# Gate projections and their Silu evacuations moved one trip later in the attention pipeline of the TensorE and ScalarE streams

A Trainium2 kernel in raw Bass, reviewed for correctness before it was run.

## The reference

~~~python
import numpy as np
import jax
import jax.numpy as jnp
def _softmax(x, axis=-1):
    return jax.nn.softmax(x, axis=axis)
def _gelu(x):
    return jax.nn.gelu(x, approximate=True)
def _silu(x):
    return jax.nn.silu(x)
def _sigmoid(x):
    return jax.nn.sigmoid(x)
def _layernorm(x, axis=-1, eps=1e-05):
    m = jnp.mean(x, axis=axis, keepdims=True)
    v = jnp.var(x, axis=axis, keepdims=True)
    return (x - m) / jnp.sqrt(v + eps)
def _scatter_add(tgt, idx, src, axis=0):
    return tgt.at[idx].add(src)
def _segment_sum(src, seg, n):
    return jax.ops.segment_sum(src, seg, n)
kernel_name = 'mk_macaron_d1_jaxref_r8_1f7a91'
def setup_inputs(seed: int=0):
    np.random.seed(seed)
    _w = jnp.asarray
    def _L0_attn_setup():
        import jax, jax.numpy as jnp
        import numpy as np
        B, L, D = (2, 256, 128)
        K, M, A = (32, 4, 4)
        H = D // K
        CK = 4
        TOTAL = 2 * D + K
        def _glorot(k, shape):
            lim = np.sqrt(6.0 / (shape[0] + shape[1]))
            return jax.random.uniform(k, shape, jnp.float32, -lim, lim)
        key = jax.random.key(seed)
        ks = jax.random.split(key, 8)
        grid = np.linspace(-np.pi / 3, np.pi / 3, M, dtype=np.float32)
        theta = np.tile(grid.reshape(1, 1, 1, 1, M), (1, 1, K, H, 1)).astype(np.float32)
        dr = np.geomspace(0.001, 0.1, K - A).astype(np.float32)
        ar = np.geomspace(0.01, 0.1, A).astype(np.float32)
        return {'x': jax.random.normal(ks[0], (B, L, D), jnp.float32), 'in_proj_w': _glorot(ks[1], (D, TOTAL)), 'conv_w': jax.random.normal(ks[2], (CK, 1, TOTAL), jnp.float32) * 0.1, 'conv_b': jnp.zeros((TOTAL,), jnp.float32), 'theta': jnp.asarray(theta), 'decay_slopes': jnp.asarray(np.log(np.exp(dr) - 1.0)), 'anchor_slopes': jnp.asarray(np.log(np.exp(ar) - 1.0)), 'score_scale': jnp.ones((K,), jnp.float32), 'deriv_logits': jnp.asarray([5.0, 0.0, 0.0], jnp.float32), 'norm_scale': jnp.ones((2 * H * M,), jnp.float32), 'W_re': _glorot(ks[3], (H * M, H)), 'W_im': _glorot(ks[4], (H * M, H)), 'out_proj_w': _glorot(ks[5], (D, D))}
    _L0_attn_in = _L0_attn_setup()
    def _L0_ffn_setup():
        import jax, jax.numpy as jnp
        import numpy as np
        B, S, D, H, E = (4, 256, 128, 512, 8)
        key = jax.random.key(seed)
        ks = jax.random.split(key, 8)
        s_d = 1.0 / np.sqrt(D)
        s_h = 1.0 / np.sqrt(H)
        return {'x': jax.random.normal(ks[0], (B, S, D), dtype=jnp.float32), 'gate_w': jax.random.uniform(ks[1], (E, D), jnp.float32, -s_d, s_d), 'gate_b': jax.random.uniform(ks[2], (E,), jnp.float32, -s_d, s_d), 'w1': jax.random.uniform(ks[3], (E, H, D), jnp.float32, -s_d, s_d), 'b1': jax.random.uniform(ks[4], (E, H), jnp.float32, -s_d, s_d), 'w2': jax.random.uniform(ks[5], (E, D, H), jnp.float32, -s_h, s_h), 'b2': jax.random.uniform(ks[6], (E, D), jnp.float32, -s_h, s_h)}
    _L0_ffn_in = _L0_ffn_setup()
    _d = {'L0_attn_x': _L0_attn_in['x'], 'L0_attn_in_proj_w': _L0_attn_in['in_proj_w'], 'L0_attn_conv_w': _L0_attn_in['conv_w'], 'L0_attn_conv_b': _L0_attn_in['conv_b'], 'L0_attn_theta': _L0_attn_in['theta'], 'L0_attn_decay_slopes': _L0_attn_in['decay_slopes'], 'L0_attn_anchor_slopes': _L0_attn_in['anchor_slopes'], 'L0_attn_score_scale': _L0_attn_in['score_scale'], 'L0_attn_deriv_logits': _L0_attn_in['deriv_logits'], 'L0_attn_norm_scale': _L0_attn_in['norm_scale'], 'L0_attn_W_re': _L0_attn_in['W_re'], 'L0_attn_W_im': _L0_attn_in['W_im'], 'L0_attn_out_proj_w': _L0_attn_in['out_proj_w'], 'L0_ffn_gate_w': _L0_ffn_in['gate_w'], 'L0_ffn_gate_b': _L0_ffn_in['gate_b'], 'L0_ffn_w1': _L0_ffn_in['w1'], 'L0_ffn_b1': _L0_ffn_in['b1'], 'L0_ffn_w2': _L0_ffn_in['w2'], 'L0_ffn_b2': _L0_ffn_in['b2']}
    _x0 = _d['L0_attn_x']
    _d['L0_attn_x'] = jax.random.normal(jax.random.fold_in(jax.random.key(seed), 1), (1, 2048, 128), dtype=_x0.dtype)
    del _x0
    return _d
def reference(L0_attn_x, L0_attn_in_proj_w, L0_attn_conv_w, L0_attn_conv_b, L0_attn_theta, L0_attn_decay_slopes, L0_attn_anchor_slopes, L0_attn_score_scale, L0_attn_deriv_logits, L0_attn_norm_scale, L0_attn_W_re, L0_attn_W_im, L0_attn_out_proj_w, L0_ffn_gate_w, L0_ffn_gate_b, L0_ffn_w1, L0_ffn_b1, L0_ffn_w2, L0_ffn_b2):
    def _L0_attn_ref(x, in_proj_w, conv_w, conv_b, theta, decay_slopes, anchor_slopes, score_scale, deriv_logits, norm_scale, W_re, W_im, out_proj_w):
        import jax, jax.numpy as jnp
        import numpy as np
        B, L, D = (2, 256, 128)
        K, M, A = (32, 4, 4)
        H = D // K
        CK = 4
        TOTAL = 2 * D + K
        def _glorot(k, shape):
            lim = np.sqrt(6.0 / (shape[0] + shape[1]))
            return jax.random.uniform(k, shape, jnp.float32, -lim, lim)
        b, l, d = x.shape
        z = x @ in_proj_w
        zp = jnp.pad(z, ((0, 0), (CK - 1, 0), (0, 0)))
        z = jax.lax.conv_general_dilated(zp, conv_w, (1,), 'VALID', dimension_numbers=('NWC', 'WIO', 'NWC'), feature_group_count=TOTAL) + conv_b
        x_val = z[..., :D].reshape(b, l, K, H)
        x_gate = jax.nn.silu(z[..., D:2 * D])
        s_raw = z[..., -K:].reshape(b, l, K, 1)
        pos = jnp.arange(l, dtype=jnp.float32)
        d_slopes = jax.nn.softplus(decay_slopes).reshape(1, 1, K - A, 1)
        dist_d = jnp.maximum(jnp.float32(l - 1) - pos, 0.0)[None, :, None, None]
        w_decay = jnp.exp(-d_slopes * dist_d)
        a_slopes = jax.nn.softplus(anchor_slopes).reshape(1, 1, A, 1)
        w_anchor = jnp.exp(-a_slopes * pos[None, :, None, None])
        time_weight = jnp.concatenate([w_decay, w_anchor], axis=2)
        p = jnp.exp(jnp.clip(score_scale[None, None, :, None] * s_raw, -20.0, 20.0))
        x5 = x_val[..., None]
        phi = x5 * theta
        cos_b, sin_b = (jnp.cos(phi), jnp.sin(phi))
        w = jax.nn.softmax(deriv_logits)
        poly = w[0] + w[1] * x5 - w[2] * jnp.square(x5)
        re_m = poly * cos_b
        im_m = poly * sin_b
        p_w = (p * time_weight)[..., None]
        flat = (b, l, K * H * M)
        merged = jnp.concatenate([(p_w * re_m).reshape(flat), (p_w * im_m).reshape(flat), jnp.broadcast_to(p_w, (b, l, K, H, M)).reshape(flat)], axis=-1)
        num_re, num_im, den = jnp.split(jnp.cumsum(merged, axis=1), 3, axis=-1)
        inv_den = 1.0 / jnp.maximum(den, jnp.float32(0.0001))
        re = (num_re * inv_den).reshape(b, l, K, H * M)
        im = (num_im * inv_den).reshape(b, l, K, H * M)
        mean_sq = (jnp.sum(jnp.square(re), -1) + jnp.sum(jnp.square(im), -1)) / (2.0 * H * M)
        rs = jax.lax.rsqrt(mean_sq[..., None] + 1e-05)
        y = re * rs * norm_scale[:H * M] @ W_re + im * rs * norm_scale[H * M:] @ W_im
        y = y.reshape(b, l, D)
        return y * x_gate @ out_proj_w
    def _L0_ffn_ref(x, gate_w, gate_b, w1, b1, w2, b2):
        import jax, jax.numpy as jnp
        import numpy as np
        B, S, D, H, E = (4, 256, 128, 512, 8)
        b, s, d = x.shape
        xf = x.reshape(-1, d)
        logits = xf @ gate_w.T + gate_b
        top1 = jnp.argmax(logits, axis=-1)
        out = jnp.zeros_like(xf)
        n_experts = w1.shape[0]
        for e in range(n_experts):
            h = jax.nn.relu(xf @ w1[e].T + b1[e])
            y = h @ w2[e].T + b2[e]
            out = out + jnp.where((top1 == e)[:, None], y, jnp.zeros((), y.dtype))
        return out.reshape(b, s, d)
    x = L0_attn_x
    x = x + 0.5 * _L0_ffn_ref(_layernorm(x, axis=-1), L0_ffn_gate_w, L0_ffn_gate_b, L0_ffn_w1, L0_ffn_b1, L0_ffn_w2, L0_ffn_b2)
    x = x + _L0_attn_ref(_layernorm(x, axis=-1), L0_attn_in_proj_w, L0_attn_conv_w, L0_attn_conv_b, L0_attn_theta, L0_attn_decay_slopes, L0_attn_anchor_slopes, L0_attn_score_scale, L0_attn_deriv_logits, L0_attn_norm_scale, L0_attn_W_re, L0_attn_W_im, L0_attn_out_proj_w)
    x = x + 0.5 * _L0_ffn_ref(_layernorm(x, axis=-1), L0_ffn_gate_w, L0_ffn_gate_b, L0_ffn_w1, L0_ffn_b1, L0_ffn_w2, L0_ffn_b2)
    return x
_drawn_inputs = setup_inputs
def setup_inputs(seed=0):
    import zlib
    import numpy as np
    out = dict(_drawn_inputs(seed))
    spreads = {'L0_attn_conv_b': (0.0, 0.1),
     'L0_attn_score_scale': (1.0, 0.6),
     'L0_attn_norm_scale': (1.0, 0.2)}
    factors = {'L0_attn_theta': 3.816, 'L0_attn_anchor_slopes': 64.0, 'L0_attn_W_im': 3.269}
    for name, (base, spread) in spreads.items():
        noise = np.random.default_rng([zlib.crc32(name.encode()), seed]).standard_normal(out[name].shape)
        drawn = base * np.exp(spread * noise) if base else spread * noise
        out[name] = jnp.asarray(drawn.astype(out[name].dtype))
    for name, factor in factors.items():
        out[name] = (out[name] * factor).astype(out[name].dtype)
    return out
~~~

## The kernel before

This version passed the check below.

Parts that the change does not touch are left out, as marked.

~~~python
from contextlib import ExitStack
import numpy as np
import concourse.bass as bass
from concourse import mybir
F32 = mybir.dt.float32
BF16 = mybir.dt.bfloat16
I32 = mybir.dt.int32
ALU = mybir.AluOpType
ACT = mybir.ActivationFunctionType
AX = mybir.AxisListType
P = 128
L = 2048
D = 128
NT = L // P
GT = 4
NG = NT // GT
CH = GT * P
E = 8
HID = 512
HC = HID // P
NBLK = NT + E - 1
RING = 6
LEAD = 3
TURNS = (NBLK - LEAD) // RING
TAIL = LEAD + TURNS * RING
K = 32
H = D // K
M = 4
ACT_M = (2, 0, 0, 2)
A = 4
CK = 4
PAD = CK - 1
TOTAL = 2 * D + K
V_TILES = (3, 2, 3, 2)
EPS = 1e-5
ROUND = 12582912.0
ROUND_POS = 8388608.0
TWO_PI = float(np.nextafter(np.float32(2 * np.pi), np.float32(0)))
RSQRT_SEED = float(0x5F3759DF)
S_DIV = 1.0 / (2.0 * H * M)
# ... lines 41 to 51 left out
def build(nc, x, gate_w, gate_b, w1, b1, w2, b2, in_w, conv_w, conv_b, theta, score_par, deriv,
          norm_scale, w_reim, out_w, out):
    with ExitStack() as ctx:
        def sb(name, shape, dt=F32):
            return ctx.enter_context(nc.sbuf_tensor(name, shape, dt))
        def pb(name, shape=(P, 512), dt=F32):
            return ctx.enter_context(nc.psum_tensor(name, list(shape), dt))
        def sem(name):
            return ctx.enter_context(nc.semaphore(name))
        pairs = nc.dram_tensor("pairs", (L, 2 * D), F32, kind="Internal").ap()
        x1_rows = nc.dram_tensor("x1_rows", (L, D), F32, kind="Internal").ap()
# ... lines 63 to 153 left out
        INV = p_c[:, 0:2 * NBLK].rearrange("p (i b) -> p i b", b=NBLK)
# ... lines 155 to 158 left out
        LOG = p_a[:, 0:P].rearrange("p (n e) -> p n e", e=E)
        RANK = p_m[:, P:2 * P].rearrange("p (e n) -> p e n", e=E)
        TOT = p_m[:, 2 * P:3 * P].rearrange("p (e n) -> p e n", e=E)
        BEFORE = p_m[:, 0:1]
        SQS = p_m[:, 3 * P:4 * P]
# ... lines 164 to 244 left out
        N_SMALL = 12 * 16
# ... lines 246 to 401 left out
                    steps.then(g_.tensor_tensor(sq[:, i:i + 2, :], sq[:, i:i + 2, :], sq[:, i + 2:i + 4, :], ALU.add))
                    g_.tensor_tensor(sq[:, i, :], sq[:, i, :], sq[:, i + 1, :], ALU.add).then_inc(sqs_ready, 1)
            token_blocks(0)
            pool.wait_ge(s_b, 32)
            g_.tensor_scalar(b2_sb[:, :, :], b2_sb[:, :, :], 0.5, 0.0, ALU.mult, ALU.add).then_inc(b2_ready, 1)
            blocks(0)
            phases(0)
            phases(1)
            imag(0)
            phases(2)
            imag(1)
            for c in range(NG):
                add_squares(c)
                if c + 3 < NG:
                    phases(c + 3)
                if c + 2 < NG:
                    imag(c + 2)
            token_blocks(1)
            blocks(1)
            pool.wait_ge(s_scat, 16 * 2 * NBLK)
        @block.scalar
        def _(act):
            steps = Steps(act, act_step)
            def normalise(f):
                act.wait_ge(rstd_ready, f + 1)
                if f:
                    act.wait_ge(xt_done, NG)
                    act.wait_ge(s_pairs, 16 * 2 * NG)
                for g in range(NG):
                    for n in range(GT * g + V_TILES[g], GT * (g + 1)):
                        nc.scalar.activation(xn[:, n, :], xr[:, n, :], ACT.Identity, scale=ln[:, 6, n:n + 1],
                                             bias=ln[:, 3, n:n + 1]).then_inc(xna_ready, 1)
            def expand_rs(c):
                act.wait_ge(root_ready, 2 + c + 1)
                if c >= 1:
                    act.wait_ge(rsp_done, c)
                nc.scalar.copy(rs[:, :, :, :].rearrange("p n k h -> p (n k) h"),
                               nw[:, 1, 0:P].rearrange("p (m a) -> p m a", a=1).broadcast_to([P, P, H])).then_inc(rs_ready, 1)
            def normalise_group(g):
                act.wait_ge(rstd_ready, 3 + g)
                act.wait_ge(xt_done, 2 * NG)
                for n in range(GT):
                    nc.scalar.activation(xn[:, GT * g + n, :], xr[:, GT * g + n, :], ACT.Identity, scale=nw[:, 1, P + n:P + n + 1],
                                         bias=ln[:, 3, n:n + 1]).then_inc(xna_ready, 1)
            def to_free(q):
                g = q % NG
                act.wait_ge(xt_done, q + 1)
                nc.scalar.copy(xT[:, PAD + CH * g:PAD + CH * (g + 1)], p_turned(q)[:, :]).then_inc(xT_ready, 1)
            normalise(0)
            to_free(0)
            to_free(1)
            act.wait_ge(pre_dve, 1)
            nc.scalar.activation(ln1[:, 1:2], ln1[:, 0:1], ACT.Exp, scale=-1.0).then_inc(pre_act, 1)
            act.wait_ge(pre_dve, 2)
            nc.scalar.activation(dl_sb[:, :], dl_sb[:, :], ACT.Exp).then_inc(pre_act, 1)
            to_free(2)
            to_free(3)
            act.wait_ge(pre_dve, 3)
            nc.scalar.activation(tw[:, :], pos[:, :], ACT.Exp, scale=ln1[:, 0:1]).then_inc(pre_act, 1)
            def blocks(f):
                b0 = NBLK * f
                def copy_x(b, r):
                    act.wait_ge(tx_done, b + b0 + 1)
                    if isinstance(b, int) and r + b0 >= 2:
                        act.wait_ge(h_done, b + b0 - 1)
                    nc.scalar.copy(xsT[:, r % 2, :], p_xs[r % 2][:, 0:P]).then_inc(xsT_ready, 1)
                def copy_w1(b, r):
                    e = act.value_load(exp_i[0:1, bass.ds(b, 1)], min_val=0, max_val=E - 1)
                    if isinstance(b, int) and r + b0 >= 2:
                        act.wait_ge(h_done, b + b0 - 1)
                    nc.scalar.copy(w1_now[:, r % 2, :], w1_sb[:, bass.ds(e, 1), :].rearrange("p a h -> p (a h)")).then_inc(w1_ready, 1)
                act.wait_ge(tok_ready, f + 1)
                if f == 0:
                    act.wait_ge(s_w1, 16)
                copy_w1(0, 0)
                copy_x(0, 0)
                copy_w1(1, 1)
                copy_x(1, 1)
                for b in range(LEAD):
                    copy_x(b + 2, b + 2)
                    copy_w1(b + 2, b + 2)
                with act.Fori(0, TURNS) as t:
                    for r in range(LEAD, LEAD + RING):
                        copy_x(t * RING + (r + 2), r + 2)
                        copy_w1(t * RING + (r + 2), r + 2)
            def values(c):
                act.wait_ge(zv_done, c + 1)
                if c >= 2:
                    act.wait_ge(poly_ready, c - 1)
                    act.wait_ge(ua_ready, sum(ACT_M[:c - 1]))
                nc.scalar.activation(val[:, c % 2, :], p_a[:, :], ACT.Identity, bias=cbv_sb[:, 0:1]).then_inc(val_ready, 1)
            def score_copy():
                act.wait_ge(s_done, 1)
                nc.scalar.copy(zs[:, 0:PAD], p_y[:, 0:PAD]).then_inc(zs_ready, 1)
                nc.scalar.copy(zs[:, PAD:PAD + CH], p_x[:, :]).then_inc(zs_ready, 1)
            def score_exp():
                act.wait_ge(sx_ready, 1)
                nc.scalar.activation(sx[:, :], sx[:, :], ACT.Exp).then_inc(ex_ready, 1)
            def gates(c):
                act.wait_ge(zg_done, c + 1)
                nc.scalar.activation(gate[:, c, :], p_b[:, :], ACT.Silu, bias=cbv_sb[:, 1:2]).then_inc(gate_ready, 1)
            def phases(c):
                if not ACT_M[c]:
                    return
                act.wait_ge(val_ready, c + 1)
                if c >= 1:
                    act.wait_ge(r_ready, c)
                act.wait_ge(th_ready, 1)
                for m in range(M - ACT_M[c], M):
                    nc.scalar.activation(ub[:, m, :], val[:, c % 2, :], ACT.Identity, scale=th_sb[:, m:m + 1]).then_inc(ua_ready, 1)
            def round_phase(c):
                act.wait_ge(u_ready, M * (c + 1) - sum(ACT_M[:c + 1]))
                act.wait_ge(ua_ready, sum(ACT_M[:c + 1]))
                if c >= 1:
                    act.wait_ge(sin_ready, c)
                nc.scalar.activation(vb[:, :, :], ub[:, :, :], ACT.Identity, bias=round_c[:, :]).then_inc(v_ready, 1)
            def trig(c):
                act.wait_ge(r_ready, c + 1)
                if c >= 2:
                    act.wait_ge(re_sums, M * (c - 1))
                nc.scalar.activation(cs[:, c % 2, :, :], vb[:, :, :], ACT.Abs).then_inc(abs_ready, 1)
                if c >= 1:
                    act.wait_ge(im_ready, c)
                nc.scalar.activation(sn[:, :, :], vb[:, :, :], ACT.Sin, scale=-TWO_PI).then_inc(sin_ready, 1)
                act.wait_ge(abs_ready, c + 1)
                nc.scalar.activation(cs[:, c % 2, :, :], cs[:, c % 2, :, :], ACT.Sin, scale=-TWO_PI, bias=half_pi[:, :]).then_inc(cos_ready, 1)
            def den_squares():
                act.wait_ge(den_ready, 1)
                nc.scalar.activation(den[:, :], den[:, :], ACT.Square, scale=float(np.sqrt(EPS / S_DIV))).then_inc(den2_ready, 1)
            def squares(c):
                if c >= 1:
                    act.wait_ge(sq_done, c)
                act.wait_ge(re_sums, M * (c + 1))
                nc.scalar.activation(sq[:, 0:M, :], num[:, 0:M, :], ACT.Square).then_inc(sq_ready, 1)
                act.wait_ge(im_sums, M * (c + 1))
                nc.scalar.activation(sq[:, M:2 * M, :], num[:, M:2 * M, :], ACT.Square).then_inc(sq_ready, 1)
            blocks(0)
            normalise(1)
            to_free(NG)
            to_free(NG + 1)
            values(0)
            score_copy()
            phases(0)
            round_phase(0)
            score_exp()
            values(1)
            gates(0)
            trig(0)
            phases(1)
            round_phase(1)
            den_squares()
            values(2)
            for c in range(NG):
                if c + 1 < NG:
                    trig(c + 1)
                if c + 3 < NG:
                    values(c + 3)
                if c + 2 < NG:
                    phases(c + 2)
                    round_phase(c + 2)
                if c + 1 < NG:
                    gates(c + 1)
                squares(c)
                if c >= 1:
                    expand_rs(c - 1)
                if c in (2, 3):
                    normalise_group(c - 2)
                    to_free(2 * NG + c - 2)
            expand_rs(NG - 1)
            normalise_group(NG - 2)
            to_free(3 * NG - 2)
            to_free(3 * NG - 1)
            blocks(1)
        @block.tensor
        def _(pe):
            mm = nc.tensor.matmul
            pe.wait_ge(const_ready, 1)
            def keep_warm(n):
                ones = ones_b[:, :].rearrange("p (a n) -> p a n", a=1).broadcast_to([P, GT, P])
                for _ in range(n):
                    mm(p_b[:, :], ones_b[:, :], ones, start=True, stop=True)
            def turn(q):
                if 2 * NG < q < 3 * NG - 1:
                    pe.wait_ge(xT_ready, q - 2)
                for n in range(GT):
                    xn_waits(pe, q, n)
                    last = nc.tensor.transpose(p_turned(q)[:, P * n:P * (n + 1)], xn[:, GT * (q % NG) + n, :], ident[:, :])
                last.then_inc(xt_done, 1)
            def xT_wait(q):
                if NG + 2 <= q < 2 * NG:
                    pe.wait_ge(xTv_ready, q - NG - 1)
                else:
                    pe.wait_ge(xT_ready, q + 1 if q < 2 * NG else q - 1)
            def logits(q):
                g = q % NG
                xT_wait(q)
                if q >= 2 * NG:
                    pe.wait_ge(val_ready, NG)
                for n in range(GT * g, GT * (g + 1)):
                    last = mm(LOG[:, n, :], xT[:, PAD + P * n:PAD + P * (n + 1)], gw_sb[:, :], start=True, stop=True)
                last.then_inc(lg_done, 1)
            def ranks(f):
                pe.wait_ge(oh_ready, f + 1)
                oh_v = oh[:, :, :].rearrange("p e n -> p (e n)")
                mm(p_m[:, P:2 * P], before[:, :], oh_v, start=True, stop=True)
                mm(p_m[:, 2 * P:3 * P], ones_b[:, :], oh_v, start=True, stop=True).then_inc(rank_done, 1)
            def slot_tokens(f):
                pe.wait_ge(in_blk_ready, 2 * (f + 1))
                pe.wait_ge(in_slot_ready, f + 1)
                for n in range(NT):
                    last = mm(p_c[:, 0:2 * NBLK], in_slot[:, :, n], in_blk[:, n, 0:2, :].rearrange("p i b -> p (i b)"),
                              start=(n == 0), stop=(n == NT - 1))
                last.then_inc(inv_done, 1)
            def blocks(f):
                b0 = NBLK * f
                def turn_x(b, r, t=0):
                    gathers = f * ((NBLK - r % RING + RING - 1) // RING) + r // RING + 1
                    pe.wait_ge(s_rows[r % RING], t * 16 + 16 * gathers)
                    nc.tensor.transpose(p_xs[r % 2][:, 0:P], rows[:, r % RING, 0, :], ident[:, :]).then_inc(tx_done, 1)
                def expert(b):
                    return pe.value_load(exp_i[0:1, bass.ds(b, 1)], min_val=0, max_val=E - 1)
                def hidden(b, r):
                    pe.wait_ge(xsT_ready, b + b0 + 1)
                    pe.wait_ge(w1_ready, b + b0 + 1)
                    for j in range(HC):
                        last = mm(p_h[r % 2][:, P * j:P * (j + 1)], w1_now[:, r % 2, P * j:P * (j + 1)], xsT[:, r % 2, :], start=True, stop=True)
                    last.then_inc(h_done, 1)
                def expert_out(b, r, e):
                    pe.wait_ge(hT_ready, b + b0 + 1)
                    if r + b0 >= 2:
                        pe.wait_ge(yb_ready, b + b0 - 1)
                    for j in range(HC):
                        last = mm(p_ys[r % 2][:, 0:P], hT[:, r % 2, P * j:P * (j + 1)],
                                  w2_sb[:, bass.ds(e, 1), j, :].rearrange("p a d -> p (a d)"),
                                  start=(j == 0), stop=(j == HC - 1))
                    last.then_inc(y_done, 1)
                pe.wait_ge(ids_ready, f + 1)
                turn_x(0, 0)
                turn_x(1, 1)
                hidden(0, 0)
                pe.wait_ge(s_w2, 16)
                for b in range(LEAD):
                    e = expert(b)
                    turn_x(b + 2, b + 2)
                    hidden(b + 1, b + 1)
                    expert_out(b, b, e)
                with pe.Fori(0, TURNS) as t:
                    for r in range(LEAD, LEAD + RING):
                        e = expert(t * RING + r)
                        turn_x(t * RING + (r + 2), r + 2, t)
                        hidden(t * RING + (r + 1), r + 1)
                        expert_out(t * RING + r, r, e)
                for b in range(TAIL, NBLK):
                    if b + 1 < NBLK:
                        hidden(b + 1, b + 1)
                    expert_out(b, b, expert(b))
            def scores():
                for c in range(NG):
                    mm(p_x[K * c:K * (c + 1), :], inw_sb[:, 2 * D:TOTAL], xT[:, PAD + CH * c:PAD + CH * (c + 1)], start=True, stop=True)
                    last = mm(p_y[K * c:K * (c + 1), 0:PAD], inw_sb[:, 2 * D:TOTAL], xT[:, CH * c:CH * c + PAD], start=True, stop=True)
                last.then_inc(s_done, 1)
            def project_values(c):
                if c >= 1:
                    pe.wait_ge(val_ready, c)
                for j in range(CK):
                    last = mm(p_a[:, :], cw_sb[:, j, 0:D], xT[:, CH * c + j:CH * c + j + CH], start=(j == 0), stop=(j == CK - 1))
                last.then_inc(zv_done, 1)
            def project_gates(c):
                if c >= 1:
                    pe.wait_ge(gate_ready, c)
                for j in range(CK):
                    last = mm(p_b[:, :], cw_sb[:, j, D:2 * D], xT[:, CH * c + j:CH * c + j + CH], start=(j == 0), stop=(j == CK - 1))
                last.then_inc(zg_done, 1)
            def spread(dst, src):
                return nc.tensor.transpose(dst, src.rearrange("p k h -> p (k h)"), ident[:, :])
            def weights(c):
                pe.wait_ge(pw_ready, 1)
                if c >= 1:
                    pe.wait_ge(g_ready, c)
                rows_c = slice(K * c, K * (c + 1))
                mm(p_c[:, :], expand[rows_c, :], pw[rows_c, :], start=True, stop=True).then_inc(pwp_done, 1)
            def group_sums():
                pe.wait_ge(sums_ready, 1)
                mm(BEFORE, earlier[:, :], den[:, CH - 1:CH], start=True, stop=True).then_inc(before_done, 1)
            def square_sums(c):
                pe.wait_ge(den2_ready, 1)
                pe.wait_ge(sqs_ready, 2 * (c + 1))
                if c >= 1:
                    pe.wait_ge(rs_ready, c)
                for n in range(GT):
                    t, rows_c = slice(P * n, P * (n + 1)), slice(K * c, K * (c + 1))
                    mm(SQS[:, K * n:K * (n + 1)], sq[:, 0, t], head_mask[:, :], start=True, stop=False)
                    mm(SQS[:, K * n:K * (n + 1)], sq[:, M, t], head_mask[:, :], start=False, stop=False)
                    last = mm(SQS[:, K * n:K * (n + 1)], den[rows_c, t], ident[rows_c, rows_c], start=False, stop=True)
                last.then_inc(sq_done, 1)
            def spread_rs(c):
                pe.wait_ge(rs_ready, c + 1)
                if c >= 1:
                    pe.wait_ge(x_ready, c)
                for n in range(GT):
                    last = spread(p_d[:, P * n:P * (n + 1)], rs[:, n, :, :])
                last.then_inc(rsp_done, 1)
            def heads(c):
                if c >= 2:
                    pe.wait_ge(yt_ready, c - 1)
                else:
                    pe.wait_ge(zs_ready, 2)
                for i in range(2 * M):
                    if i == 0:
                        pe.wait_ge(re_sums, M * (c + 1))
                    if i == M:
                        if 1 <= c < NG - 1:
                            square_sums(c - 1)
                        pe.wait_ge(im_sums, M * (c + 1))
                    last = mm(p_hd[c % 2][:, :], wbd_sb[:, i, :, :].rearrange("p k h -> p (k h)"), num[:, i, :],
                              start=(i == 0), stop=(i == 2 * M - 1))
                last.then_inc(w_done, 1)
            def outputs(c):
                pe.wait_ge(yt_ready, c + 1)
                for n in range(GT):
                    last = mm(p_d[:, P * n:P * (n + 1)], ygt[:, P * n:P * (n + 1)], ow_sb[:, :], start=True, stop=True)
                last.then_inc(o_done, 1)
            pe.wait_ge(s_x[0], 16)
            keep_warm(18)
            for q in range(NG):
                turn(q)
            pe.wait_ge(s_small, N_SMALL)
            for q in range(NG):
                logits(q)
            ranks(0)
            keep_warm(20)
            slot_tokens(0)
            keep_warm(16)
            blocks(0)
            pe.wait_ge(s_x1[0], 16)
            keep_warm(24)
            turn(NG)
            turn(NG + 1)
            turn(NG + 2)
            turn(NG + 3)
            pe.wait_ge(wbd_ready, 2 * M)
            xT_wait(NG)
            project_values(0)
            xT_wait(NG + 1)
            xT_wait(2 * NG - 1)
            scores()
            project_values(1)
            project_gates(0)
            weights(0)
            project_values(2)
            group_sums()
            weights(1)
            project_gates(1)
            project_values(3)
            for c in range(NG + 1):
                if c == NG - 1:
                    keep_warm(12)
                    square_sums(c - 1)
                if c < NG:
                    heads(c)
                if c == NG - 1:
                    logits(2 * NG)
                if c == NG:
                    keep_warm(12)
                if c >= 1:
                    spread_rs(c - 1)
                if c + 2 < NG:
                    weights(c + 2)
                if 2 <= c < NG:
                    turn(2 * NG + c - 2)
                if c >= 1:
                    outputs(c - 1)
                if c + 2 < NG:
                    project_gates(c + 2)
                if c == NG - 1:
                    square_sums(NG - 1)
            logits(2 * NG + 1)
            turn(3 * NG - 2)
            keep_warm(4)
            logits(3 * NG - 2)
            keep_warm(14)
            turn(3 * NG - 1)
            logits(3 * NG - 1)
            ranks(1)
            keep_warm(10)
            slot_tokens(1)
            keep_warm(16)
            blocks(1)
        @block.vector
        def _(dve):
            steps, roots = Steps(dve, dve_step), Steps(dve, root_ready)
            v = nc.vector
            ts, tt, stt = v.tensor_scalar, v.tensor_tensor, v.scalar_tensor_tensor
            def over(ap, n):
                return ap.rearrange("p (a m) -> p a m", a=1).broadcast_to([ap.shape[0], n, ap.shape[1]])
            def each(ap, n):
                return ap.rearrange("p (m a) -> p m a", a=1).broadcast_to([ap.shape[0], ap.shape[1], n])
            def rsqrt(y, a, t):
                steps.then(ts(y.bitcast(I32), a.bitcast(I32), -0.5, RSQRT_SEED, ALU.mult, ALU.add))
                for i in range(3):
                    steps.then(stt(t, y, -0.5, y, ALU.mult, ALU.mult))
                    steps.then(tt(t, t, a, ALU.mult))
                    (roots if i == 2 else steps).then(stt(y, t, 1.5, y, ALU.add, ALU.mult))
            def row_stats(n0, nt, loads=None):
                for n in range(n0, n0 + nt):
                    if loads and n % GT == 0:
                        dve.wait_ge(loads[n // GT], 16)
                    steps.did(v.bn_stats(st[:, n, :], xr[:, n, :]))
            def moments(n0, nt, var):
                tiles, at = slice(0, nt), slice(n0, n0 + nt)
                steps.wait()
                steps.did(tt(ln[:, 0, tiles], st[:, at, 1], st[:, at, 4], ALU.subtract))
                steps.did(tt(ln[:, 1, tiles], st[:, at, 1], st[:, at, 4], ALU.add))
                steps.then(tt(ln[:, 2, tiles], st[:, at, 2], st[:, at, 5], ALU.add))
                steps.did(stt(ln[:, 3, tiles], ln[:, 0, tiles], 0.25, ln[:, 0, tiles], ALU.mult, ALU.mult))
                steps.did(ts(ln[:, 4, tiles], ln[:, 1, tiles], 0.5, None, ALU.mult))
                steps.then(ts(ln[:, 2, tiles], ln[:, 2, tiles], 1.0 / D, EPS, ALU.mult, ALU.add))
                steps.then(tt(var, ln[:, 2, tiles], ln[:, 3, tiles], ALU.add))
            def normalise(q, n0, rstd, ahead=0):
                tiles = range(V_TILES[q % NG] if q < 2 * NG else GT)
                for n in tiles:
                    ts(xn[:, n0 + n, :], xr[:, n0 + n, :], ln[:, 4, ahead + n:ahead + n + 1], rstd[:, ahead + n:ahead + n + 1],
                       ALU.subtract, ALU.mult).then_inc(xn_ready, 1)
            def norm(f):
                row_stats(0, NT, (s_x, s_x1)[f])
                moments(0, NT, ln[:, 5, :])
                rsqrt(ln[:, 6, :], ln[:, 5, :], ln[:, 7, :])
                stt(ln[:, 3, :], ln[:, 4, :], -1.0, ln[:, 6, :], ALU.mult, ALU.mult).then_inc(rstd_ready, 1)
                if f:
                    dve.wait_ge(xt_done, NG)
                    dve.wait_ge(s_pairs, 16 * 2 * NG)
                for g in range(NG):
                    normalise(NG * f + g, GT * g, ln[:, 6, :], GT * g)
            def route(f):
                dve.wait_ge(lg_done, NG * (f + 1))
                by_token = lg[:, :, :].rearrange("p e n -> p n e")
                steps.then(tt(by_token, LOG, over(gb_sb[:, :], NT), ALU.add))
                steps.then(v.tensor_reduce(mx[:, :], by_token, AX.X, ALU.max))
                steps.then(tt(rt[:, 0, :, :], lg[:, :, :], over(mx[:, :], E), ALU.is_equal))
                steps.then(tt(rt[:, 0, :, :], rt[:, 0, :, :], each(rev_e[:, :], NT), ALU.mult))
                steps.then(v.tensor_reduce(mx[:, :], rt[:, 0, :, :].rearrange("p e n -> p n e"), AX.X, ALU.max))
                tt(oh[:, :, :], rt[:, 0, :, :], over(mx[:, :], E), ALU.is_equal).then_inc(oh_ready, 1)
                dve.wait_ge(rank_done, f + 1)
                steps.then(v.tensor_tensor_scan(rt[:, 1, :, :].rearrange("p e n -> p (e n)"),
                                                first_tile[:, :, :].rearrange("p e n -> p (e n)"),
                                                p_m[:, 2 * P:3 * P], 0.0, ALU.mult, ALU.add))
                steps.did(tt(rt[:, 0, :, :], rt[:, 1, :, :], TOT, ALU.subtract))
                steps.then(ts(re8[:, 0, :], rt[:, 1, :, NT - 1], 1.0 / P, 0.5 - 1.0 / (2 * P), ALU.mult, ALU.add))
                steps.did(tt(rt[:, 0, :, :], rt[:, 0, :, :], RANK, ALU.add))
                steps.then(ts(re8[:, 0, :], re8[:, 0, :], ROUND_POS, ROUND_POS, ALU.add, ALU.subtract))
                steps.then(v.tensor_tensor_scan(re8[:, 1, :], ones_e[:, :], re8[:, 0, :], 0.0, ALU.mult, ALU.add))
                steps.then(tt(re8[:, 2, :], re8[:, 1, :], re8[:, 0, :], ALU.subtract))
                steps.then(stt(rt[:, 0, :, :], each(re8[:, 2, :], NT), float(P), rt[:, 0, :, :], ALU.mult, ALU.add))
                steps.then(tt(rt[:, 0, :, :], rt[:, 0, :, :], oh[:, :, :], ALU.mult))
                steps.then(v.tensor_reduce(mx[:, :], rt[:, 0, :, :].rearrange("p e n -> p n e"), AX.X, ALU.add))
                steps.then(ts(slot_b[:, :], mx[:, :], 1.0 / P, 1.0 / (2 * P) - 0.5, ALU.mult, ALU.add))
                steps.then(ts(slot_b[:, :], slot_b[:, :], ROUND, ROUND, ALU.add, ALU.subtract))
                tt(in_blk[:, :, 2, :], each(slot_b[:, :], NBLK), over(blk_no[:, :], NT), ALU.is_equal).then_inc(slot_ready, 1)
                steps.then(stt(slot_s[:, :], slot_b[:, :], -float(P), mx[:, :], ALU.mult, ALU.add))
                if f == 0:
                    dve.wait_ge(wbd_ready, 2 * M)
                tt(in_slot, over(slot_s[:, :], P), slot_no[:, :, :], ALU.is_equal).then_inc(in_slot_ready, 1)
                steps.then(tt(cmp_b[:, :, :], each(blk_no[0:1, :], E), over(re8[0:1, 1, :], NBLK), ALU.is_ge))
                steps.then(v.tensor_reduce(exp_f[:, :], cmp_b[:, :, :], AX.X, ALU.add))
                ts(exp_i[:, :], exp_f[:, :], float(E - 1), None, ALU.min).then_inc(ids_ready, 1)
                dve.wait_ge(inv_done, f + 1)
                steps.then(stt(inv[:, 0, :], INV[:, 0, :], 0.0, no_tok[:, :], ALU.is_equal, ALU.mult))
                steps.then(stt(inv[:, 0, :], INV[:, 0, :], float(P), inv[:, 0, :], ALU.mult, ALU.add))
                stt(tok_i[:, :], inv[:, 0, :], -float(P), INV[:, 1, :], ALU.add, ALU.add).then_inc(tok_ready, 1)
                dve.wait_ge(ids_ready, f + 1)
                dve.wait_ge(tok_ready, f + 1)
            def blocks(f):
                b0 = NBLK * f
                def relu(b, r):
                    e = dve.value_load(exp_i[0:1, bass.ds(b, 1)], min_val=0, max_val=E - 1)
                    dve.wait_ge(h_done, b + b0 + 1)
                    if isinstance(b, int) and r + b0 >= 2:
                        dve.wait_ge(y_done, b + b0 - 1)
                    for j in range(HC):
                        last = ts(hT[:, r % 2, P * j:P * (j + 1)], p_h[r % 2][:, P * j:P * (j + 1)],
                                  b1_sb[:, bass.ds(e, 1), j], 0.0, ALU.add, ALU.max)
                    last.then_inc(hT_ready, 1)
                    return e
                def add_x(b, r, e):
                    tt(rows[:, r % RING, 1, :], rows[:, r % RING, 1, :],
                       b2_sb[:, bass.ds(e, 1), :].rearrange("p a d -> p (a d)"), ALU.add).then_inc(xb_ready, 1)
                def sums(b, r):
                    dve.wait_ge(y_done, b + b0 + 1)
                    dve.wait_ge(xb_ready, b + b0 + 1)
                    stt(res[:, bass.ds(b, 1), :].rearrange("p a d -> p (a d)"), p_ys[r % 2][:, 0:P], 0.5,
                        rows[:, r % RING, 1, :], ALU.mult, ALU.add).then_inc(yb_ready, 1)
                if f == 0:
                    dve.wait_ge(s_b, 32)
                    dve.wait_ge(b2_ready, 1)
                add_x(0, 0, relu(0, 0))
                for b in range(LEAD):
                    add_x(b + 1, b + 1, relu(b + 1, b + 1))
                    sums(b, b)
                with dve.Fori(0, TURNS) as t:
                    for r in range(LEAD, LEAD + RING):
                        e = relu(t * RING + (r + 1), r + 1)
                        add_x(t * RING + (r + 1), r + 1, e)
                        sums(t * RING + r, r)
                for b in range(TAIL, NBLK):
                    if b + 1 < NBLK:
                        add_x(b + 1, b + 1, relu(b + 1, b + 1))
                    sums(b, b)
            def prelude():
                dve.wait_ge(s_small, N_SMALL)
                dve.wait_ge(pos_ready, NG)
                slope = sp_sb[:, CK + 2:CK + 3]
                ts(ln1[:, 0:1].bitcast(I32), slope.bitcast(I32), 0x7FFFFFFF, None, ALU.bitwise_and).then_inc(pre_dve, 1)
                steps.then(v.tensor_reduce(dmix[:, 0:1], dl_sb[:, :], AX.X, ALU.max))
                ts(dl_sb[:, :], dl_sb[:, :], dmix[:, 0:1], None, ALU.subtract).then_inc(pre_dve, 1)
                steps.then(ts(head_i[:, :], head_i[:, :], K - 1, None, ALU.bitwise_and))
                steps.then(ts(anchor[:, 0:1], head_i[:, :], float(K - A), None, ALU.is_ge))
                steps.did(ts(anchor[:, 1:2], anchor[:, 0:1], 2.0, -1.0, ALU.mult, ALU.add))
                steps.then(ts(anchor[:, 2:3], anchor[:, 0:1], -float(L - 1), float(L - 1), ALU.mult, ALU.add))
                steps.did(ts(pos[:, :], pos[:, :], anchor[:, 1:2], anchor[:, 2:3], ALU.mult, ALU.add))
                dve.wait_ge(pre_act, 1)
                steps.then(ts(ln1[:, 2:3], ln1[:, 1:2], 2.0, None, ALU.add))
                steps.then(v.reciprocal(ln1[:, 2:3], ln1[:, 2:3]))
                steps.then(tt(ln1[:, 1:2], ln1[:, 1:2], ln1[:, 2:3], ALU.mult))
                steps.then(tt(ln1[:, 2:3], ln1[:, 1:2], ln1[:, 1:2], ALU.mult))
                steps.then(ts(ln1[:, 3:4], ln1[:, 2:3], 1.0 / 15, None, ALU.mult))
                for n in range(13, 1, -2):
                    steps.then(stt(ln1[:, 3:4], ln1[:, 3:4], 1.0 / n, ln1[:, 2:3], ALU.add, ALU.mult))
                steps.then(stt(ln1[:, 3:4], ln1[:, 3:4], 1.0, ln1[:, 1:2], ALU.add, ALU.mult))
                steps.then(ts(ln1[:, 4:5], slope, 0.0, None, ALU.max))
# ... lines 931 to 1041 left out
def kernel(**inputs):
# ... lines 1043 to 1070 left out
    args = [nc.dram_tensor(f"in_{k}", v.shape, mybir.dt.from_np(v.dtype), kind="ExternalInput").ap()
            for k, v in arrays.items()]
    out = nc.dram_tensor("out_x", (L, D), F32, kind="ExternalOutput").ap()
# ... lines 1074 to 1077 left out
~~~

## The change

The change reschedules the gate path of the attention stage. On ScalarE, the Silu for chunk c moves from trip c-1 to trip c and sits straight after `trig(c + 1)`. On TensorE, the matching projections of chunks 2 and 3 move one trip later, behind `outputs(0)` and `outputs(1)`, so heads and row spreading reach the array sooner. The number of projections, evacuations and semaphore increments is unchanged.

~~~diff
--- before.py
+++ after.py
@@ -553,15 +553,15 @@
             values(2)
             for c in range(NG):
                 if c + 1 < NG:
                     trig(c + 1)
+                if c >= 1:
+                    gates(c)
                 if c + 3 < NG:
                     values(c + 3)
                 if c + 2 < NG:
                     phases(c + 2)
                     round_phase(c + 2)
-                if c + 1 < NG:
-                    gates(c + 1)
                 squares(c)
                 if c >= 1:
                     expand_rs(c - 1)
                 if c in (2, 3):
@@ -770,10 +770,10 @@
                 if 2 <= c < NG:
                     turn(2 * NG + c - 2)
                 if c >= 1:
                     outputs(c - 1)
-                if c + 2 < NG:
-                    project_gates(c + 2)
+                if 1 <= c < NG - 1:
+                    project_gates(c + 1)
                 if c == NG - 1:
                     square_sums(NG - 1)
             logits(2 * NG + 1)
             turn(3 * NG - 2)
~~~

## The check

The check is the build for the chip, then a run in the instruction-level simulator with its race detector on. The run must end, and the outputs must be finite and agree with the reference within bounds. The ways it can end:

A. it passes
B. a data race: two accesses to the same memory (SBUF, PSUM or DRAM) that nothing orders, a PSUM bank conflict among them
C. a semaphore race: a wait that different increments can meet, or an increment or clear that is not ordered with a wait and can change what the wait sees
D. deadlock or hang: instructions wait on each other for ever, whether the build finds the cycle, the simulator stops, or the run times out
E. NaN or inf turns up in an output or on the way
F. wrong values: finite, but they differ from the reference by more than the check allows
G. a read of memory that was never written or still holds another tile's data, or an access out of bounds
H. the build refuses the kernel: no space, an operand or instruction that the hardware rules do not allow, or a check of the builder such as low-precision accumulation
I. the chip stops the program with an error

## The review, before the run

**Counts.** ScalarE still runs `gates(0)` in the prologue, then `gates(1)`, `gates(2)`, `gates(3)` on trips 1, 2, 3. TensorE runs `project_gates(0)` and `(1)` in the prologue. `if 1 <= c < NG - 1` then gives `project_gates(2)` on trip 1 and `(3)` on trip 2. There are four increments each of `zg_done` and `gate_ready`, in order, so each wait names a unique increment.

**Deadlock.** `project_gates(2)` waits `gate_ready >= 2`, which is `gates(1)` on ScalarE trip 1. Its own wait is `zg_done >= 2`, from the prologue.
- `gates(2)` on ScalarE trip 2 waits for a projection behind `outputs(0)`. The old `gates(3)` stood at the same point, after `trig(3)`, and waited on the same TensorE position, so no new cycle appears there.
- `gates(3)` on trip 3 waits for `project_gates(3)`, behind `outputs(1)`. That needs `expand_rs(1)`, `normalise_group(0)`'s predecessors and `turn(8)`, all reachable from ScalarE trip 2 or earlier. `square_sums(2)` and everything after it already followed `outputs(1)`. This is safe.

**The `gate` buffer.** `gate[:, c, :]` has one slot per chunk, so nothing is overwritten. The VectorE reader is not shown. `gates(c)` still precedes `expand_rs(c)` in ScalarE order, so a reader ordered by either `gate_ready` or the spread scale remains covered.

**`p_b` between projections.** `project_gates(c)` waits `gate_ready >= c` before overwriting the bank, and `gates(c)` waits `zg_done >= c + 1` before reading it. This pair is sound.

**`p_b` against `keep_warm`.** This place deserves the least trust. `keep_warm` writes the same bank, `mm(p_b[:, :], ones_b[:, :], ones, start=True, stop=True)`, and contains no wait. Its safety rests entirely on where it is called. The call in question is `if c == NG - 1: keep_warm(12)`, at the top of TensorE trip 3.

Before the change:
- `project_gates(3)` was issued on TensorE trip 1 and `gates(3)` ran on ScalarE trip 2, ahead of `expand_rs(1)`.
- TensorE trip 2 contains `spread_rs(1)`, whose `pe.wait_ge(rs_ready, c + 1)` asks for `rs_ready >= 2`, the increment of `expand_rs(1)`.
- The Silu read of `p_b` therefore came before that increment, and the trip 3 warm-up came after the wait. The order was implied, but it was real.

After the change:
- TensorE trip 2 runs `heads(2)`, `spread_rs(1)`, `turn(8)`, `outputs(1)`, `project_gates(3)`. Trip 3 opens with `keep_warm(12)`.
- No instruction and no wait lies between the last projection matmul, which raises `zg_done` to 4, and the first warm-up matmul into the same 512 columns.
- `gates(3)` is now the first ScalarE work of trip 3 and is released by that same `zg_done = 4`. The `rs_ready >= 2` wait lies before `project_gates(3)` and `expand_rs(1)` precedes `gates(3)`, so that chain no longer covers the read.
- Nothing on TensorE waits for `gate_ready >= 4` before the warm-up.

Twelve 512-column matmuls therefore stream into `p_b` while ScalarE starts reading it. The Trainium skill's PSUM page says a TensorE write and a ScalarE read of one bank and quadrant at the same time is a bank collision, which the hardware neither arbitrates nor stalls. Even without the overlap, the data would be wrong. Each warm-up product is 128 ones summed, so part or all of chunk 3's gate would be about Silu(128 + bias). The race detector should report the unordered write and read before the output comparison is reached.

**The other warm-up.** `keep_warm(12)` on trip 4 precedes `spread_rs(3)`. By then TensorE has passed `square_sums(3)`, which needs `squares(3)`, issued after `gates(3)`. That call is ordered.

**Shapes, dtypes, numerics.** All operands are unchanged. No new allocation or uninitialised read appears.

Chances: A 4%, B 88%, C 1%, D 3%, E 0.5%, F 2.5%, G 0.5%, H 0.3%, I 0.2%.

Forecast: B

## The result

The version failed with a data race.

~~~text
PsumBankConflict: PSUM bank conflict (core 0): Activation READ(p_b) and the earlier PE WRITE(p_b) both use PSUM bank 3, partitions 0-31, and nothing orders them: the earlier instruction is PE instruction #476 and engine Activation is only synchronized with PE instructions through #464. Two engines may not access one 2048-byte PSUM bank within the same 32-partition quadrant at the same time, reads included and whether or not their bytes overlap (here partitions 0-127 on PE and 0-127 on Activation): the bank is one single-ported RAM per partition and the hardware does not arbitrate. On trn2 the NEFF runs to completion and NRT reports TRAINIUM_NC_ERROR_TYPE_PSUM_COLLISION (NRT_EXEC_COMPLETED_WITH_ERR, code 1004), a colliding read can return corrupted data and a colliding Activation or DVE write is mostly dropped; measured for every pairing of a PE write, an Activation read or write and a DVE read or write in one block, clean across quadrants and across banks. Order the two with a semaphore wait, or put them on different banks. (neuron-cc's scheduler fences such pairs, in a pass concourse does not run; Tile serializes the accesses to each PSUM bank.)
Prior Instruction I-2238 :  PE Matmult out=[dt.float32@p_b_set:[[512, 128], [1, 512]]] in=[dt.bfloat16@ones_b_set:[[128, 128], [0, 4], [1, 128]], dt.bfloat16@ones_b_set:[[128, 128], [1, 128]]] start_tensor_calc=True stop_tensor_calc=True tile_size=(128, 128) tile_position=(0, 0) 
Current Instruction I-1002 : ACT Activation wait:S[zg_done]>=4 out=[dt.float32@gate_set+1536:[[2048, 128], [1, 512]]] in=[dt.float32@p_b_set:[[512, 128], [1, 512]], dt.float32@cbv_sb_set+1:[[2, 128], [1, 1]], 1, 0] func=ActivationFunctionType.Silu  update:S[gate_ready]++1
~~~

## The repair

A later version passed the same check. Against the failing version:

~~~diff
--- before.py
+++ after.py
@@ -570,22 +570,22 @@
             expand_rs(NG - 1)
             normalise_group(NG - 2)
             to_free(3 * NG - 2)
             to_free(3 * NG - 1)
             blocks(1)
         @block.tensor
         def _(pe):
             mm = nc.tensor.matmul
             pe.wait_ge(const_ready, 1)
-            def keep_warm(n):
+            def keep_warm(n, bank=p_b):
                 ones = ones_b[:, :].rearrange("p (a n) -> p a n", a=1).broadcast_to([P, GT, P])
                 for _ in range(n):
-                    mm(p_b[:, :], ones_b[:, :], ones, start=True, stop=True)
+                    mm(bank[:, :], ones_b[:, :], ones, start=True, stop=True)
             def turn(q):
                 if 2 * NG < q < 3 * NG - 1:
                     pe.wait_ge(xT_ready, q - 2)
                 for n in range(GT):
                     xn_waits(pe, q, n)
                     last = nc.tensor.transpose(p_turned(q)[:, P * n:P * (n + 1)], xn[:, GT * (q % NG) + n, :], ident[:, :])
                 last.then_inc(xt_done, 1)
             def xT_wait(q):
                 if NG + 2 <= q < 2 * NG:
@@ -749,19 +749,20 @@
             project_gates(0)
             weights(0)
             project_values(2)
             group_sums()
             weights(1)
             project_gates(1)
             project_values(3)
             for c in range(NG + 1):
                 if c == NG - 1:
-                    keep_warm(12)
+                    pe.wait_ge(g_ready, NG)
+                    keep_warm(6, p_c)
                     square_sums(c - 1)
                 if c < NG:
                     heads(c)
                 if c == NG - 1:
                     logits(2 * NG)
                 if c == NG:
                     keep_warm(12)
                 if c >= 1:
                     spread_rs(c - 1)
~~~

## Which parts matter

Each of these was run through the same check:

- only the part of the repair at lines 579 to 582 (from `def keep_warm(n):`) of the failing version: failed with a data race, as before

## Why

**The fault.** `keep_warm` writes the bank that holds the gate projections and contains no wait of its own: `mm(p_b[:, :], ones_b[:, :], ones, start=True, stop=True)`. Its safety depends on what surrounds each call. The change moved the gate work past the point that protected the call at the top of TensorE trip 3, `if c == NG - 1: keep_warm(12)`.

**Order before the change.** `project_gates(3)` was issued on TensorE trip 1. `gates(3)` ran on ScalarE trip 2, ahead of `expand_rs(1)`, which raises `rs_ready` to 2. On TensorE trip 2, `spread_rs(1)` waits for `rs_ready` 2. The Silu read of `p_b` was therefore finished before TensorE reached the warm-up. No line stated that order; it came from the position of `gates(3)` in ScalarE's program.

**Order after the change.** `project_gates(3)` is the last TensorE work of trip 2, behind `spread_rs(1)` and `outputs(1)`. The warm-up follows at once, with no wait between. `gates(3)` is the first ScalarE work of trip 3, behind `expand_rs(1)`. The `rs_ready` wait now says nothing about it.

**The message, counted out.** The ScalarE instruction waits `S[zg_done]>=4` and writes `gate_set+1536`. Since 3 × 512 = 1536, this is `gates(3)`. Its wait orders it after the last matmul of `project_gates(3)`.

The tool says ScalarE is synchronized with TensorE through #464 and that the conflicting write is #476. The printed write has `ones_b` for both operands and `p_b` for output, so it is a warm-up matmul. The gap of 12 equals the length of `keep_warm(12)`. If #464 is the matmul that raised `zg_done` to 4, then #476 is the last of the twelve. In the simulated order that write came before the Silu read.

**The repair.** The repair has two lines at the call site.
- `keep_warm(6, p_c)` takes the warm-up off `p_b`, so this warm-up can no longer overwrite chunk 3's projection before `gates(3)` reads it.
- `pe.wait_ge(g_ready, NG)` states the order for the new bank. `weights(c)` writes `p_c` and waits `g_ready >= c` before overwriting it, so `g_ready` counts releases of that bank. `weights(3)`, the last, is issued on trip 1, and by the same pattern a count of `NG` should mean that its result has been consumed.

This is a real cure: the conflicting pair of accesses no longer exists.

The `bank=p_b` parameter is only the means. Run alone, that part failed with a data race as before, as it must, because every call still used the default. The call-site lines alone were not run; `keep_warm(6, p_c)` needs the parameter to exist. The drop from 12 to 6 matmuls has no part in the ordering. The trip 4 `keep_warm(12)` stays on `p_b` in the passing version.

**A smaller alternative, not run.** `pe.wait_ge(gate_ready, NG)` before the original `keep_warm(12)` would order the pair directly. It would hold TensorE idle until the Silu ends, which works against a warm-up.

**Not settled.** Whether `keep_warm(6, p_c)` would pass without the `g_ready` wait, or with 12 matmuls, was not run. The VectorE code that raises `g_ready` is left out. The detector stopped at its first finding, so no output of the failing version was compared.

## On a chip

It would do harm on a chip: the Trainium skill's PSUM page says a TensorE write and a ScalarE read of one bank and quadrant at the same time is a collision that the hardware does not arbitrate, and that the read can return wrong data. By the code, even without such an overlap, warm-up matmuls that land first leave sums of 128 ones where chunk 3's projection stood, so its gates become about Silu(128 + bias).

## The review in hindsight

The review named the fault, the bank, both instructions and the letter. The deciding step was to leave the matched pair `project_gates` and `gates`, which it had found sound, and look for any other writer of `p_b`. It then asked what ordered that writer: "Its safety rests entirely on where it is called" is its sentence on `keep_warm`.

It next reconstructed the hidden order of the earlier version, `gates(3)` before `expand_rs(1)` before `rs_ready` 2 before the warm-up. It showed that moving `gates(3)` behind `expand_rs(1)` takes the read out of that chain. The tool's `zg_done>=4`, its `gate_set+1536` and the gap of twelve instructions agree with it.

It also cleared the trip 4 call through `square_sums(3)`, and the passing version leaves that call on `p_b`. No real flaw shows in the argument.

## What to carry to other kernels

When a producer and its consumer are both moved later, list every other writer of their buffer, dummy matmuls included, and find again the wait that orders each one against the consumer. A wait on an unrelated semaphore may have protected the buffer only because the read stood ahead of that increment in its engine's program; moving the read behind it removes the protection without touching any wait. A helper that writes PSUM with no wait of its own must be checked at each call, and moving it to another bank needs an order behind that bank's last reader.
